# A change to a kernel

A Trainium2 kernel in raw Bass. Each change is traced through the code before it is run; then its result is given, and at the end why.

## The inputs

From the reference program:

~~~python
kernel_name = 'mk_conv_seq_d4_conv_nchw128_r2_38d5db'
~~~

The reference program's inputs, by name, type and shape:

~~~text
x: float32 [32, 64, 56, 56]
L0_conv_w1: float32 [64, 64, 3, 3]
L0_conv_gamma1: float32 [64]
L0_conv_beta1: float32 [64]
L0_conv_w2: float32 [64, 64, 3, 3]
L0_conv_gamma2: float32 [64]
L0_conv_beta2: float32 [64]
L1_conv_ln_g: float32 [64]
L1_conv_ln_b: float32 [64]
L1_conv_in_proj_w: float32 [64, 16]
L1_conv_conv_w: float32 [32, 4]
L1_conv_conv_b: float32 [32]
L1_conv_x_proj_w: float32 [33, 32]
L1_conv_dt_proj_w: float32 [32, 1]
L1_conv_dt_proj_b: float32 [32]
L1_conv_A_log: float32 [32, 16]
L1_conv_D: float32 [32]
L1_conv_out_proj_w: float32 [16, 32]
L2_conv_W1: float32 [32, 4, 64]
L2_conv_b1: float32 [32, 4]
L2_conv_W2: float32 [32, 4, 4, 3, 3]
L2_conv_b2: float32 [32, 4]
L2_conv_W3: float32 [32, 64, 4]
L2_conv_b3: float32 [32, 64]
L3_conv_k_td: float32 [9, 64, 64]
L3_conv_k_dt: float32 [9, 64, 64]
L3_conv_k_lr: float32 [9, 64, 64]
L3_conv_k_rl: float32 [9, 64, 64]
~~~

## The kernel

This version passes the check below. Parts that the changes do not touch are left out, as marked.

~~~python
from contextlib import ExitStack
import concourse.bass as bass
from concourse import mybir
ALU = mybir.AluOpType
ACT = mybir.ActivationFunctionType
F32 = mybir.dt.float32
BF16 = mybir.dt.bfloat16
F32R = mybir.dt.float32r
P = 128
C = 64
HC = 4
GR = 4
DI = 32
NS = 16
H = W = 56
HW = H * W
HALF = W // 2
PIX = H * HALF
KW = 9
# ... lines 20 to 42 stand in the diff
    at, out = 0, {}
    for name, n in pack:
# ... lines 45 to 47 left out
def build(nc, x, pack_a, pack_c, pack_p, pack_d, pack_s, out):
    N = x.shape[0]
    PAIRS = N // 2
    QT = 4
    QR = HALF // QT
    QN = QR * W
    T = 448
    TR = T // W
    KT = HW // T
    ST = 2 * KT
    UN = 4 * GR
    IMG = 8
    GROUPS = N // IMG
    GP = PAIRS // GROUPS
    SPAN = GP * ST
    TILES = PAIRS * ST
    RB = 8
    NB = H // RB
    BN = RB * HALF
    BLOCKS = NB * IMG
# ... lines 68 to 74 left out
    y2 = nc.dram_tensor("y2_nchw", (N, C, H, W), F32, kind="Internal").ap()
    copies = nc.dram_tensor("delta_copy", (2, P, T), F32, kind="Internal").ap()
    conv3 = nc.dram_tensor("conv3_pairs", (N, P, PIX), F32, kind="Internal").ap()
    x3 = nc.dram_tensor("x3_column_pairs", (N, P, H + 2, HALF + 1), F32, kind="Internal").ap()
    with ExitStack() as ctx:
        def sem(name):
            return ctx.enter_context(nc.semaphore(name))
        def sb(stack, name, shape, dt=F32):
            return stack.enter_context(nc.sbuf_tensor(name, shape, dt))
        ps = ctx.enter_context(nc.psum_tensor("ps", [P, 8, 512], F32))
# ... lines 85 to 93 left out
        with ExitStack() as m:
# ... lines 95 to 101 left out
            dlt = sb(m, "dlt", [P, 2, T])
# ... lines 103 to 109 stand in the diff
            lnx = sb(m, "lnx", [P, T])
# ... lines 111 to 132 left out
                hs = sb(states, "hs", [P, UN, T + 1])
# ... lines 134 to 147 left out
        pads_zeroed = sem("pads_zeroed")
        S = {n: sem("c_" + n) for n in (
# ... lines 150 to 156 left out
        spread_in = [sem(f"c_spread_in{i}") for i in range(SLOTS)]
        D = {n: sem("d_" + n) for n in (
# ... lines 159 to 164 stand in the diff
        img_stored = [sem(f"d_img_stored{i}") for i in range(IMG)]
# ... lines 166 to 169 left out
        def wps(name, i, n):
            a = cp[name][0] + i * n
            return wp[:, a:a + n]
        def wcs(name, i, n):
            a = cc[name][0] + i * n
            return wc[:, a:a + n]
# ... lines 176 to 201 left out
        def conv_dve(v, s, ready, i, b, last=False):
# ... lines 203 to 242 left out
        def rstd_act(a, s):
# ... lines 244 to 246 left out
            a.activation(col(8), col(14), ACT.Exp, scale=-0.5).then_inc(s["stat_rstd"], 1)
# ... lines 248 to 252 left out
        UB = [0, 1, 2, 0, 1, 2, 0, 1, 2, 3, 0, 1, 2, 3]
        assert len(UB) == ST
# ... lines 255 to 269 stand in the diff
                self.p, self.t, self.ahead = p, t, False
                self.tile = p * ST + t
                self.next = p * ST + (t + 1)
                self.next_u = UB[(t + 1) % ST]
# ... lines 274 to 312 stand in the diff
            elif back == "z":
                pe.wait_ge(S["sz_ready"], n + 2)
            else:
                pe.wait_ge(S[{"u": "u_ready", "dt": "d_relu"}[back]], n + 1)
        def tmp_pe(pe, st, name, emit):
            n, bank = st.tmp(name)
            wait_bank(pe, st, name)
            emit(ps[:, TMP_BANK + bank, 0:T]).then_inc(S["tmp_done"], 1)
        def conv_tap(pe, st, k):
# ... lines 322 to 338 stand in the diff
                    return pe.matmul(o, wdt[:, :], u[:, st.far_u, :], start=True, stop=True)
            elif name.startswith("bc"):
                def emit(o):
                    return pe.matmul(o, wcs("spread_bc", int(name[2:]), P), u[:, st.next_u, :], start=True, stop=True)
            elif name == "lnc":
                pe.wait_ge(S["x_relu"], st.ln + 1)
                def emit(o):
                    return pe.matmul(o, wcs("centre", 0, P), xres[:, :], start=True, stop=True)
            else:
                pe.wait_ge(S["squared"], st.ln + 1)
# ... lines 349 to 388 left out
        def ln_load(sp, st):
            if not (st.ahead and st.k == 0):
                sp.wait_ge(S["scaled"], st.ln)
            a = st.ln_k * T
            for dst, src in ((lnx, x), (lny, y2)):
                v = src.rearrange("(g n) c h w -> g (n c) (h w)", n=2)
                sp.dma_start(dst[:, :], v[st.ln_pair, :, a:a + T]).then_inc(S["ln_loaded"], 16)
        def ln_prescale(a, st):
            a.wait_ge(S["ln_loaded"], (st.ln + 1) * 32)
            a.activation(lny[:, :], lny[:, :], ACT.Identity, bias=col(SHIFT2), scale=col(SCALE2))\
                .then_inc(S["x_scaled"], 1)
        def ln_sum(g, st):
            g.wait_ge(S["x_scaled"], st.ln + 1)
            g.tensor_tensor(lny[:, :], lny[:, :], lnx[:, :], ALU.add).then_inc(S["x_summed"], 1)
        def ln_relu(a, st):
            a.wait_ge(S["x_summed"], st.ln + 1)
            if not (st.ahead and st.k == 0):
                a.wait_ge(S["centred"], st.ln)
            a.activation(xres[:, :], lny[:, :], ACT.Relu).then_inc(S["x_relu"], 1)
        def ln_scale(g, st):
            g.wait_ge(S["rstd"], st.ln + 1)
            g.tensor_tensor(xcen[:, :], xcen[:, :], lny[:, :], ALU.mult).then_inc(S["scaled"], 1)
        def ln_shift(a, st):
            a.wait_ge(S["scaled"], st.ln + 1)
            if not st.ahead:
                a.wait_ge(S["out_mm"], st.ln_out + 2)
            k = st.ln_k * T + 3
            a.activation(xn[:, k:k + T], xcen[:, :], ACT.Identity, bias=vec_c(1), scale=vec_c(0)).then_inc(S["xn_ready"], 1)
# ... lines 417 to 438 left out
            g.tensor_tensor(dlt[:, 1, :], dlt[:, 0, :], u[:, st.far_u, :], ALU.mult).then_inc(S["delta_u"], 1)
# ... lines 440 to 467 left out
                sp.wait_ge(S["exp_done"], st.tile * UN + 2)
            sp.wait_ge(S["delta"], st.next + 1)
            sp.dma_start(copies[st.par], dlt[:, 0, :]).then_inc(S["dlt_stored"], 16)
        def load_spread(sp, st, j, first=False):
            b, grp = j // GR, j % GR
            if j == 0:
                sp.wait_ge(S["dlt_stored"], st.tile * 16 + 16)
            if not first:
                sp.wait_ge(S["scan_done"], (st.tile - 1) * UN + (j + 9))
            lo = DI * grp + 8 * b
            src = copies[st.t % 2, lo:lo + 8].partition_broadcast(NS)
            sp.dma_start(da[:, j % SLOTS, :], src).then_inc(spread_in[j % SLOTS], 16)
        def unit(st, j):
            return (st, j) if j < UN else (Step(st.p, st.t + 1) if st.t + 1 < ST else Step(st.p + 1, 0), j - UN)
        def spread_du(pe, st, j):
            b, grp = j // GR, j % GR
            if j == 0:
                pe.wait_ge(S["stacked"], (st.tile + 1) * 192)
            pe.wait_ge(S["scan_done"], st.tile * UN + j + 5)
            pe.matmul(ps[:, DU_BANK + j % 4, 0:T], seld[0:96, b, :], stack[:, st.t % 2, grp, :],
                      start=True, stop=True).then_inc(S["du_spread"], 1)
        def decay(a, st, j):
            a.wait_ge(spread_in[j % SLOTS], st.tile * (UN // SLOTS * 16) + (j // SLOTS + 1) * 16)
            a.activation(da[:, j % SLOTS, :], da[:, j % SLOTS, :], ACT.Exp, scale=nega[:, j:j + 1])\
                .then_inc(S["exp_done"], 1)
        def drive(v, st, j):
            n = st.tile * UN + j
            v.wait_ge(S["du_spread"], n + 2)
            if j == 0:
                v.wait_ge(S["bc_ready"], st.tile * 2 + 1)
            du = ps[:, DU_BANK + j % 4, 0:T]
            v.tensor_tensor(du, du, bsp[:, st.t % 2, 0, :], ALU.mult).then_inc(S["dbu_done"], 1)
# ... lines 500 to 546 left out
        def store(sp, tile, par, img, k):
            sp.wait_ge(S["out_evac"], tile * 2 + 5)
            sp.dma_start(x3[img, :, 1 + k * TR:1 + (k + 1) * TR, :], otile[:, par, :, :]).then_inc(S[f"out_stored{par}"], 16)
        def ended(p, t):
# ... lines 551 to 553 left out
            before = p * KT + (t // 2 if par else (t - 1) // 2)
# ... lines 555 to 558 left out
        STEPS = 220
        def direction(m):
            return 0 if m < 56 else 1 if m < 112 else 2 if m < 167 else 3
        def position(m):
            return {0: m, 1: 110 - m, 2: m - 111, 3: 221 - m}[direction(m)]
        def mms_before(m):
# ... lines 565 to 588 stand in the diff
                work[slot] += PE_US[e[0]]
                return slot
            steps = [m for m in range(1, 222) if m != 111]
            for g in range(GROUPS - 1):
                first = (g + 1) * SPAN * UN + STEPS_FROM
                room = SPAN * UN - STEPS_FROM - 18
                before = 0
# ... lines 596 to 612 stand in the diff
                if m == 111:
                    continue
                out.append(("step", GROUPS - 1, m))
                if blocks and m % 8 == 4:
# ... lines 617 to 627 stand in the diff
            return R if g < LAST else R2
        def event_at(tile, j, late):
            return EV_AT.get(tile * UN + j - late)
        def wait_rows(e, g, k):
            if g < LAST:
                e.wait_ge(images_in, (g + 1) * IMG * 16)
            else:
                e.wait_ge(rows_in[k], 16)
# ... lines 636 to 654 stand in the diff
                for ab in range(2):
                    mm = pe.matmul(ps[:, bank, 0:BN], lw[:, ky * 2 + ab, :],
# ... lines 657 to 666 stand in the diff
                pe.wait_ge(D["copied"], G * COPIES + 2)
            else:
                if m == 112:
                    pe.wait_ge(D["copied"], G * COPIES + 86)
                pe.wait_ge(D["row"], G * STEPS + (mms_before(m) + 1))
            for s in range(KS):
# ... lines 673 to 679 stand in the diff
            if bank == TAIL_BANK:
# ... lines 681 to 685 left out
            v.tensor_tensor(dst, ps[:, bank, 0:BN],
                            bedge[:, 0 if k == 0 else 2 if k == NB - 1 else 1, :], ALU.add).then_inc(D["cv_evac"], 1)
        def keep_block(sp, g, b):
            k, i = b // IMG, b % IMG
            n = BLOCK_NO[(g, b)]
            sp.wait_ge(D["cv_evac"], n + 2)
            sp.dma_start(conv3[g * IMG + i, :, k * BN:(k + 1) * BN], staged[:, n % 2, :]).then_inc(staged_out[n % 2], 16)
# ... lines 693 to 766 left out
        def load_block(sp, g, b):
            k, i = b // IMG, b % IMG
            n, t = BLOCK_NO[(g, b)], tile_of(g, b)
            sp.wait_ge(S["out_stored0"], (t // 2 + 2) * 16)
            sp.wait_ge(S["out_stored1"], ((t + 1) // 2 + 2) * 16)
            sp.wait_ge(D["cv_done"], n + 1)
            sp.dma_start(xin[:, n % XIN, :, :], x3[g * IMG + i, :, k * RB:k * RB + RB + 2, :]).then_inc(xin_loaded[n % XIN], 16)
        def load_taps(sp, G, d):
            sp.wait_ge(D["row"], G * STEPS + (55 * d + 1))
            n = (d + 1) % 4
            sp.dma_start(ws[:, n % 2, :], pack_s[:, n * KS * P:(n + 1) * KS * P]).then_inc(ws_in[n % 2], 16)
        def middle(m):
            return m % 55 == 30 if m < 111 else (m - 1) % 55 == 30
        block = ctx.enter_context(nc.Block())
        @block.sync
        def _(sp):
            sp.dma_start(wa[:, :], pack_a).then_inc(wa_in, 16)
            sp.wait_ge(pads_zeroed, 1)
            def load_x(i, b):
                im = i * 2 + b
                rows = x[im].rearrange("c (r two) w -> c r two w", two=2)
                sp.dma_start(xpad[0:C, b, 1:HALF + 1, 1:W + 1], rows[:, :, 1, :]).then_inc(sa[f"in_loaded{b}"], 16)
                sp.dma_start(xpad[C:P, b, 0:HALF, 1:W + 1], rows[:, :, 0, :]).then_inc(sa[f"in_loaded{b}"], 16)
            load_x(0, 0)
            load_x(0, 1)
            sp.dma_start(wp[:, :], pack_p).then_inc(pack_in, 16)
# ... lines 793 to 809 stand in the diff
            with sp.Fori(0, PAIRS - 1) as i:
# ... lines 811 to 819 stand in the diff
            sp.wait_ge(S["ready"], 1)
            for j in range(4):
                load_spread(sp, Step(0, 0), j, first=True)
            for part in (1, 2):
# ... lines 824 to 829 stand in the diff
                    tile, ub, s, k, par, before, img = ended(p, t)
# ... lines 831 to 866 stand in the diff
                if kind == "block":
# ... lines 868 to 871 left out
        def _(pe):
# ... lines 873 to 893 left out
            for half in range(2):
# ... lines 895 to 897 left out
                mm = pe.matmul(ps[o, 7, 0:1], wd[:, cd["b3"][0]:cd["b3"][1]], wd[:, cd["ones"][0]:cd["ones"][1]],
                               start=False, stop=True)
            mm.then_inc(D["prep_mm"], 1)
            pe.matmul(ps[:, 0, 0:P], wps("dt_rows", 0, P)[0:HC, :], wps("dt_rows", 1, P)[0:HC, :],
# ... lines 902 to 908 stand in the diff
            pe_task(pe, st, "dt")
# ... lines 910 to 912 left out
                pe_task(pe, st, name)
# ... lines 914 to 920 stand in the diff
            pe.wait_ge(S["ready"], 1)
# ... lines 922 to 927 left out
            for p in range(PAIRS):
                for t in range(ST):
# ... lines 930 to 954 stand in the diff
            for kind, g, n in TAIL:
# ... lines 956 to 962 stand in the diff
            a.activation(signs[:, 0, :, :], wa[:, ca["conv1"][0]:ca["conv1"][1]].rearrange("p (t m) -> p t m", m=P),
# ... lines 964 to 972 left out
            for b in range(2):
                a.wait_ge(sa[f"stored{b}"], 16 * PAIRS + 16)
# ... lines 975 to 1005 left out
            a.activation(nega[:, :], wps("a_log", 0, UN), ACT.Exp).then_inc(S["prep"], 1)
# ... lines 1007 to 1045 left out
            for p in range(PAIRS):
                for t in range(ST):
# ... lines 1048 to 1055 stand in the diff
                                a.preload_act_table_set("natural_log_exp_and_others")
                            elif name.startswith("cast"):
                                cast_part(a, st, int(name[4]))
                            elif name == "evacuate":
                                evacuate(a, tile, par, before)
# ... lines 1061 to 1075 stand in the diff
                        g = FIRST_AT.get(st.tile * UN + j)
# ... lines 1077 to 1083 stand in the diff
            for i in range(IMG):
                for half in range(2):
# ... lines 1086 to 1096 left out
            for i in range(IMG):
                a.wait_ge(img_stored[i], GROUPS * 32)
        @block.vector
        def _(v):
# ... lines 1101 to 1114 left out
            batch_stats(v, sbm, 2, SCALE2, SHIFT2)
# ... lines 1116 to 1124 stand in the diff
            v.wait_ge(D["prep_mm"], 1)
            n = [0]
            def step(ins):
                n[0] += 1
                ins.then_inc(D["prep_v"], 1)
# ... lines 1130 to 1165 left out
            for i, lo_ in enumerate((0, RB, H - RB)):
# ... lines 1167 to 1172 stand in the diff
            v.sem_inc(S["exp_done"], 2)
# ... lines 1174 to 1182 left out
            for p in range(PAIRS):
                for t in range(ST):
# ... lines 1185 to 1208 stand in the diff
                else:
                    new_row(v, g, n)
        @block.gpsimd
        def _(g):
            g.memset(hs[:, :, :], 0.0).then_inc(D["zeroed"], 1)
# ... lines 1214 to 1230 left out
            for p in range(PAIRS):
                for t in range(ST):
                    st = Step(p, t)
# ... lines 1234 to 1249 stand in the diff
    cols, n = columns(layout)
# ... lines 1251 to 1270 left out
def lay_out(np, a):
# ... lines 1272 to 1274 left out
    pa = pack(np, {
        "conv1": pair_blocks(np, c1, 0), "conv2": pair_blocks(np, c2, 0),
        "halves": np.tile(eye / 2, (2, 2)),
        "vecs": np.concatenate([two(a[f"L0_conv_{n}"]) for n in ("gamma1", "beta1", "gamma2", "beta2")]
                               + [np.full((P, 1), EPS, np.float32)], 1)}, PACK_A)
# ... lines 1280 to 1299 stand in the diff
    sel_d = np.zeros((3, 4, HC, 2, 4, NS, HC, 2), np.float32)
# ... lines 1301 to 1307 left out
    block = np.zeros((2, C, 2, C), np.float32)
# ... lines 1309 to 1311 left out
    res = np.zeros((2, C, 2, C), np.float32)
# ... lines 1313 to 1320 stand in the diff
        "vecs": np.concatenate([two(a["L1_conv_ln_g"]), two(a["L1_conv_ln_b"]), four(a["L1_conv_conv_b"]),
# ... lines 1322 to 1328 left out
    pd = pack(np, {
        "w1b1": np.concatenate([a["L2_conv_W1"].reshape(P, C), a["L2_conv_b1"].reshape(P, 1)], 1),
        "w2": w2.reshape(P, 9 * P), "w3": a["L2_conv_W3"].transpose(0, 2, 1).reshape(P, C),
        "ident": np.tile(eye, (2, 1)), "b3": a["L2_conv_b3"], "ones": np.ones((P, 1), np.float32),
# ... lines 1333 to 1348 left out
~~~

## The check

Each version is built for the chip and then run in the instruction-level simulator with its race detector on. The run must end, and the outputs must be finite and agree with the reference within bounds. A version can fail by a data race, a semaphore race, a deadlock, NaN or inf, wrong values, a read of memory that it has not written, or a refusal by the build. The simulator fills memory that was never written with NaN and refuses most reads of bytes that still belong to an earlier tile.

## Change 1, to the kernel above

~~~diff
--- before.py
+++ after.py
@@ -20,23 +20,23 @@
 KS = 5
 PADS = 2
 EPS = 1e-5
-PE_AT = {0: ["tap0"], 1: ["last3", "tap1"], 2: ["tap2", "tap3"], 3: ["z"], 4: ["project"], 5: ["lnc"], 6: ["bc0"],
-         7: ["dt"], 8: ["sum0", "bc1"], 9: ["lnv"], 11: ["sum1"], 14: ["sum2"]}
+PE_AT = {0: ["tap0"], 1: ["last3"], 2: ["tap1"], 3: ["z"], 4: ["project"], 5: ["lnc"], 6: ["bc0"],
+         7: ["dt"], 8: ["sum0", "bc1"], 9: ["lnv"], 11: ["sum1"], 13: ["blk"], 14: ["sum2"]}
 PE_US = {"tap": 0.9, "las": 0.95, "pro": 1.1, "z": 0.9, "lnc": 0.95, "lnv": 0.95, "bc0": 0.9, "bc1": 0.9, "dt": 0.9,
-         "sum": 0.95, "spread": 0.2, "skip": 0.9, "block": 2.25, "step": 1.9}
+         "sum": 0.95, "blk": 2.25, "spread": 0.2, "skip": 0.9, "block": 2.25, "step": 1.9}
 ACT_AT = {0: ["prescale"], 4: ["relu", "cast0"], 5: ["silu", "u", "z", "exp"], 6: ["evacuate"], 7: ["lnc", "cast1"], 8: ["bc0"],
           9: ["dt"], 10: ["dt2", "bc1"], 11: ["lnv"], 15: ["shift", "clip"]}
 DVE_AT = {3: ["gate"]}
 POOL_AT = {1: ["add_x"], 4: ["rest0"], 7: ["rest1"], 10: ["delta_log"], 12: ["scale"], 15: ["delta_u"]}
-SP_AT = {2: ["copy"], 8: ["part0"], 11: ["part1"], 13: ["part2"], 14: ["store"]}
+SP_AT = {2: ["copy"], 8: ["part0"], 11: ["part1"], 10: ["pack"], 13: ["part2"], 14: ["store"]}
 LEAD = {"du": 3, "decay": 4, "drive": 1, "load": 11}
 SLOTS = 16
 TASKS = [{"tap0": "u"}.get(n, n) for j in range(16) for n in PE_AT.get(j, ())
-         if n[:2] in ("bc", "ln", "z", "dt") or n == "tap0"]
+         if n[:2] in ("bc", "ln", "z", "dt", "bl") or n == "tap0"]
 PACK_A = [("conv1", 6 * P), ("conv2", 6 * P), ("halves", P), ("vecs", 5)]
-PACK_C = [("gate_in", 2 * P), ("spread_bc", 2 * P), ("reduce_n", 4 * DI), ("skip", P), ("proj_out", C),
+PACK_C = [("gate_in", P), ("spread_bc", 2 * P), ("reduce_n", 4 * DI), ("skip", P), ("proj_out", C),
           ("residual", 2 * C), ("centre", P), ("average", P), ("vecs", 6)]
-PACK_P = [("conv_in", 2 * P), ("taps", 4 * P), ("select_d", 4 * P), ("dt_rows", 2 * P), ("a_log", 16)]
+PACK_P = [("conv_in", P), ("taps", 2 * P), ("select_d", 4 * P), ("dt_rows", 2 * P), ("a_log", 16)]
 PACK_D = [("w1b1", C + 1), ("w2", 9 * P), ("w3", C), ("ident", C), ("b3", C), ("ones", 1), ("b2", 1)]
 PACK_S = [("scan", 4 * KS * P)]
 def columns(pack):
@@ -103,7 +103,8 @@
             pv = sb(m, "pv", [P, 4, IMG, HALF + 2 * PADS])
             xn = sb(m, "xn", [P, 3 + HW])
             wc = sb(m, "wc", [P, ncc])
-            wtap = sb(m, "wtap", [P, 2, 4, P])
+            wtap = sb(m, "wtap", [P, 2, P])
+            xpack = sb(m, "xpack", [P, 2, T + 2])
             wdt = sb(m, "wdt", [P, P])
             nega = sb(m, "nega", [P, UN])
             seld = sb(m, "seld", [P, 4, P], BF16)
@@ -159,6 +160,7 @@
             "zeroed", "x3_zeroed", "prep_mm", "prep_v", "cv_done", "cv_evac", "mm", "row", "copied")}
         ws_in = [sem(f"d_ws_in{i}") for i in range(2)]
         xin_loaded = [sem(f"d_xin_loaded{i}") for i in range(XIN)]
+        packed = [sem(f"c_packed{i}") for i in range(2)]
         staged_out = [sem(f"d_staged_out{i}") for i in range(2)]
         images_in = sem("d_images_in")
         rows_in = [sem(f"d_rows_in{i}") for i in range(H // RB)]
@@ -255,15 +257,6 @@
         BC = ["bc0", "bc1"]
         AHEAD = [("lnc", 0), ("lnv", 0), ("u", 0), ("z", 0), ("dt", 0), ("lnc", 1), ("lnv", 1), ("bc0", 0), ("bc1", 0),
                  ("lnc", 2), ("lnv", 2), ("u", 1), ("z", 1), ("dt", 1)]
-        BASE = len(AHEAD)
-        AT = {}
-        for t in range(ST):
-            for name in TASKS:
-                if not name.startswith("ln") or t < 4 or t >= 11:
-                    AT[(t, name)] = len(AT)
-        ORDER = list(AT)
-        TMP = len(AT)
-        assert TMP % 2 == 0
         DU_BANK, SCNN_BANK, TMP_BANK, Y_BANK, O_BANK = 0, 4, 5, 7, 7
         class Step:
             def __init__(self, p, t):
@@ -274,39 +267,71 @@
                 self.par = (t + 1) % 2
                 ft = (t + 2) % ST
                 self.far = p * ST + (t + 2)
-                self.far_s, self.far_k, self.far_u = ft // KT, ft % KT, UB[ft]
-                self.far_xn = (p + (t + 2) // ST) * KT + ft % KT + 1
-                self.has_ln = t < 4 or t >= 11
-                self.ln = p * KT + (t + 3 if t < 4 else t - 4)
-                self.ln_k = t + 3 if t < 4 else t - 11
-                self.ln_pair = p if t < 4 else (p + 1) % PAIRS
+                self.far_u = UB[ft]
+                soon, late = (3 if p else 4), ST - 4
+                self.has_ln = t < soon or t >= late and p + 1 < PAIRS
+                self.ln_pair = p if t < soon else (p + 1) % PAIRS
+                self.ln_k = t + KT - soon if t < soon else t - late
+                self.ln = self.ln_pair * KT + self.ln_k
                 self.ln_out = self.tile
             def tmp(self, name):
-                i = AT[(self.t, name)]
-                return self.p * TMP + (i + BASE), (i + BASE) % 2
+                return TASK_DONE[(self.tile, name)], BANK_NO[(self.tile, name)] % 2
             def two_back(self, name):
-                i = AT[(self.t, name)] - 2
-                t, back = ORDER[i]
-                st = Step(self.p, t if i >= 0 else t - ST)
-                return back, st.next if back.startswith("bc") else st.ln if back.startswith("ln") else st.far
+                return TASK_LIST[BANK_NO[(self.tile, name)] - 2]
+        FAR = ("tap0", "tap1", "u", "z", "dt", "dt2", "delta_log", "clip", "delta_u")
+        NEXT = ("bc0", "bc1", "cast0", "cast1", "rest0", "rest1", "copy", "part0", "part1", "part2")
+        def stands(st, name):
+            if name in FAR:
+                return st.far < TILES
+            if name in NEXT:
+                return st.next < TILES
+            return st.has_ln or name not in ("lnc", "lnv", "prescale", "relu", "shift", "add_x", "scale")
         class Ahead:
             def __init__(self, k):
                 self.k, self.ahead = k, True
                 self.par, self.next, self.next_u = 0, 0, 0
-                self.far, self.far_s, self.far_k, self.far_u, self.far_xn = k, 0, k, UB[k], k + 1
+                self.far, self.far_u = k, UB[k]
                 self.ln, self.ln_k, self.ln_pair, self.ln_out = k, k, 0, 0
             def tmp(self, name):
                 i = AHEAD.index((name, self.k))
                 return i, i % 2
             def two_back(self, name):
                 i = AHEAD.index((name, self.k)) - 2
-                return AHEAD[i] if i >= 0 else None
+                return TASK_LIST[i] if i >= 0 else None
+        def tile_of(g, b):
+            k, i = b // IMG, b % IMG
+            return (g * GP + i // 2) * ST + i % 2 * KT + min(k + 1, KT - 1)
+        BLOCKS_LEFT = sorted(((g, b) for g in range(GROUPS) for b in range(BLOCKS)), key=lambda e: (tile_of(*e), e[1]))
+        BLOCK_NO = {e: n for n, e in enumerate(BLOCKS_LEFT)}
+        BLOCK_AT = {}
+        TASK_LIST = [(n, k) for n, k in AHEAD]
+        TASK_DONE, BANK_NO, Z_DONE, done = {}, {}, {k: AHEAD.index(("z", k)) + 1 for k in range(2)}, len(AHEAD)
+        for tile in range(TILES):
+            st = Step(tile // ST, tile % ST)
+            for name in TASKS:
+                if name == "blk":
+                    if not BLOCKS_LEFT or tile < tile_of(*BLOCKS_LEFT[0]) + 2:
+                        continue
+                    BLOCK_AT[tile] = BLOCKS_LEFT.pop(0)
+                    TASK_LIST.append((name, BLOCK_NO[BLOCK_AT[tile]]))
+                elif not stands(st, name):
+                    continue
+                else:
+                    TASK_LIST.append((name, st.next if name.startswith("bc") else st.ln if name.startswith("ln") else st.far))
+                BANK_NO[(tile, name)] = len(TASK_LIST) - 1
+                if name != "blk":
+                    TASK_DONE[(tile, name)] = done
+                    done += 1
+                    if name == "z":
+                        Z_DONE[st.far] = done
         def wait_bank(pe, st, name):
             back = st.two_back(name)
             if back is None:
                 return
             back, n = back
-            if back.startswith("bc"):
+            if back == "blk":
+                pe.wait_ge(D["cv_evac"], n + 2)
+            elif back.startswith("bc"):
                 pe.wait_ge(S["bc_ready"], n * 2 + int(back[2:]) + 1)
             elif back.startswith("ln"):
                 pe.wait_ge(S["squared" if back == "lnc" else "var_copied"], n + 1)
@@ -322,17 +347,23 @@
             n, bank = st.tmp("u")
             if k == 0:
                 wait_bank(pe, st, "u")
-                pe.wait_ge(S["xn_ready"], st.far_xn)
-            a = st.far_k * T + k
-            mm = pe.matmul(ps[:, TMP_BANK + bank, 0:T], wtap[:, st.far_s, k, :], xn[:, a:a + T],
-                           start=(k == 0), stop=(k == 3))
-            if k == 3:
+                pe.wait_ge(packed[st.far % 2], st.far // 2 * 32 + 32)
+            mm = pe.matmul(ps[:, TMP_BANK + bank, 0:T], wtap[:, k, :], xpack[:, st.far % 2, 2 * k:2 * k + T],
+                           start=(k == 0), stop=(k == 1))
+            if k == 1:
                 mm.then_inc(S["tmp_done"], 1)
+        def pack_pixels(sp, tile):
+            if tile >= 2:
+                sp.wait_ge(S["tmp_done"], Z_DONE[tile - 2])
+            s, k = tile % ST // KT, tile % KT
+            sp.wait_ge(S["xn_ready"], tile // ST * KT + k + 1)
+            for shift in range(2):
+                sp.dma_start(xpack[C * shift:C * shift + C, tile % 2, :],
+                             xn[C * s:C * s + C, k * T + shift:k * T + shift + T + 2]).then_inc(packed[tile % 2], 16)
         def pe_task(pe, st, name):
             if name == "z":
                 def emit(o):
-                    a = st.far_k * T + 3
-                    return pe.matmul(o, wcs("gate_in", st.far_s, P), xn[:, a:a + T], start=True, stop=True)
+                    return pe.matmul(o, wcs("gate_in", 0, P), xpack[:, st.far % 2, 2:T + 2], start=True, stop=True)
             elif name == "dt":
                 pe.wait_ge(S["u_ready"], st.far + 1)
                 def emit(o):
@@ -565,24 +596,22 @@
             return m - 1 if m < 112 else m - 2
         def last_of(d):
             return 55 * (d + 1)
-        LATE = {"dve": 2, "act": 6, "first": -3, "load": -8, "keep": 8}
+        LATE = {"dve": 2, "act": 6, "first": -3, "load": -8}
         FETCH, STEPS_FROM = 4 * UN, 6 * UN + 4
-        def tile_of(g, b):
-            k, i = b // IMG, b % IMG
-            return (g * GP + i // 2) * ST + i % 2 * KT + min(k + 1, KT - 1)
         def pe_work():
             out = []
-            for t in range(TILES):
+            for tile in range(TILES):
                 for j in range(UN):
                     us = PE_US["spread"]
                     for name in PE_AT.get(j, ()):
-                        if Step(0, t % ST).has_ln or not name.startswith("ln"):
+                        if name == "blk" and tile not in BLOCK_AT:
+                            continue
+                        if Step(tile // ST, tile % ST).has_ln or not name.startswith("ln"):
                             us += PE_US[name[:3]] + (PE_US["skip"] if name == "sum0" else 0)
                     out.append(us)
             return out
         def slots_of_events():
             work, at = pe_work(), {}
-            last = TILES * UN - 8
             def place(e, slots):
                 slot = min((n for n in slots if n not in at), key=lambda n: (work[n - 1] + 2 * work[n] + work[n + 1], n))
                 at[slot] = e
@@ -596,17 +625,10 @@
                 for n, m in enumerate(steps):
                     want = first + n * room // STEPS + (6 if m >= 112 else 0)
                     before = place(("step", g, m), range(max(before + 3, want - 1), max(before + 4, want + 2)))
-            tail = []
-            for g in range(GROUPS):
-                for b in sorted(range(BLOCKS), key=lambda b: (tile_of(g, b), b)):
-                    ready = (tile_of(g, b) + 2) * UN + 8
-                    if ready > last - 4:
-                        tail.append(("block", g, b))
-                    else:
-                        place(("block", g, b), range(ready, min(ready + 16, last)))
-            return at, tail
-        EV_AT, LEFT = slots_of_events()
-        assert all(b % IMG == IMG - 1 for _, _, b in LEFT)
+            return at
+        EV_AT = slots_of_events()
+        LEFT = [("block", g, b) for g, b in BLOCKS_LEFT]
+        assert all(g == GROUPS - 1 and b % IMG == IMG - 1 for _, g, b in LEFT)
         def tail_events():
             out, blocks = [], list(LEFT)
             for m in range(1, 222):
@@ -617,11 +639,8 @@
                     out.append(blocks.pop(0))
             return out
         TAIL = tail_events()
-        EVENTS = [EV_AT[n] for n in sorted(EV_AT)] + TAIL
-        assert len(EVENTS) == GROUPS * (BLOCKS + STEPS)
-        BLOCK_NO = {e[1:]: n for n, e in enumerate([e for e in EVENTS if e[0] == "block"])}
+        assert len(EV_AT) + len(TAIL) + len(BLOCK_AT) == GROUPS * (BLOCKS + STEPS)
         FIRST_AT = {n + LATE["first"]: e[1] for n, e in EV_AT.items() if e[0] == "step" and e[2] == 1}
-        PREVIOUS = dict(zip(EVENTS[1:], EVENTS))
         LAST = GROUPS - 1
         assert all(TAIL.index(e) < TAIL.index(("step", LAST, e[2] // IMG * RB - 3)) for e in LEFT)
         def image_of(g):
@@ -636,19 +655,8 @@
                 for event in LEFT:
                     if event[2] // IMG == k:
                         e.wait_ge(D["cv_evac"], BLOCK_NO[event[1:]] + 2)
-        def bank_free(pe, event):
-            before = PREVIOUS.get(event)
-            if before is None:
-                return
-            kind, g, n = before
-            if kind == "block":
-                pe.wait_ge(D["cv_evac"], BLOCK_NO[(g, n)] + 2)
-            else:
-                pe.wait_ge(D["row"], g * STEPS + mms_before(n) + 2)
-        def conv_block(pe, g, b, bank=SCNN_BANK):
+        def conv_block(pe, g, b, bank):
             n = BLOCK_NO[(g, b)]
-            if bank == SCNN_BANK:
-                bank_free(pe, ("block", g, b))
             pe.wait_ge(xin_loaded[n % XIN], n // XIN * 16 + 16)
             pe.wait_ge(D["cv_evac"], n + 1)
             for ky in range(3):
@@ -657,10 +665,8 @@
                                    xin[:, n % XIN, ky:ky + RB, ab:ab + HALF],
                                    start=(ky + ab == 0), stop=(ky + ab == 3))
             mm.then_inc(D["cv_done"], 1)
-        def conv_step(pe, G, m, alone=False):
+        def conv_step(pe, G, m):
             d = direction(m)
-            if not alone and PREVIOUS[("step", G, m)][0] == "block":
-                bank_free(pe, ("step", G, m))
             if m == last_of(d) - 54 + (d >= 2):
                 pe.wait_ge(ws_in[d % 2], G * 32 + (d // 2 * 16 + 16))
             if m == 1:
@@ -673,7 +679,7 @@
                 mm = pe.matmul(ps[:, SCNN_BANK, 0:IMG * HALF], ws[:, d % 2, s * P:(s + 1) * P],
                                pv[:, (m - 1) % 4, :, s:s + HALF], start=(s == 0), stop=(s == KS - 1))
             mm.then_inc(D["mm"], 1)
-        def block_out(v, g, b, bank=SCNN_BANK):
+        def block_out(v, g, b, bank):
             k, i = b // IMG, b % IMG
             n = BLOCK_NO[(g, b)]
             v.wait_ge(D["cv_done"], n + 1 + XIN)
@@ -793,17 +799,10 @@
             sp.dma_start(wd[:, :], pack_d).then_inc(pack_in, 16)
             sp.dma_start(wc[:, :], pack_c).then_inc(pack_in, 16)
             sp.dma_start(ws[:, 0, :], pack_s[:, 0:KS * P]).then_inc(ws_in[0], 16)
-            sp.wait_ge(D["zeroed"], 1)
-            blank = hs[:, :, :].rearrange("p n f -> p (n f)")
-            for rows in (0, H + 1):
-                sp.dma_start(x3[0:N, :, rows, :].rearrange("n p w -> p n w"),
-                             blank[:, 0:N * (HALF + 1)].rearrange("p (n w) -> p n w", w=HALF + 1))\
-                    .then_inc(D["x3_zeroed"], 16)
             with sp.Fori(0, PAIRS - 1) as i:
                 for b in range(2):
                     sp.wait_ge(sa["split"], i * 2 + (b + 1))
                     load_x(i + 1, b)
-            sp.wait_ge(D["x3_zeroed"], 32)
             barrier(sp, 1)
             sp.dma_start(yin[:, 0, :], y1[0]).then_inc(sbm["in_loaded0"], 16)
             sp.dma_start(yin[:, 1, :], y1[1]).then_inc(sbm["in_loaded1"], 16)
@@ -811,9 +810,18 @@
                 for b in range(2):
                     sp.wait_ge(sbm["padded"], i * 4 + (b + 1) * 2)
                     sp.dma_start(yin[:, b, :], y1[i * 2 + (2 + b)]).then_inc(sbm[f"in_loaded{b}"], 16)
+            sp.wait_ge(D["zeroed"], 1)
+            blank = hs[:, :, :].rearrange("p n f -> p (n f)")
+            for rows in (0, H + 1):
+                sp.dma_start(x3[0:N, :, rows, :].rearrange("n p w -> p n w"),
+                             blank[:, 0:N * (HALF + 1)].rearrange("p (n w) -> p n w", w=HALF + 1))\
+                    .then_inc(D["x3_zeroed"], 16)
             barrier(sp, 2)
-            for k in range(3):
-                ln_load(sp, Ahead(k))
+            ln_load(sp, Ahead(0))
+            ln_load(sp, Ahead(1))
+            pack_pixels(sp, 0)
+            ln_load(sp, Ahead(2))
+            pack_pixels(sp, 1)
             st = Ahead(0)
             copy_delta(sp, st)
             stack_part(sp, st, 0)
@@ -824,6 +832,8 @@
                 stack_part(sp, st, part)
             for j in range(4, LEAD["load"]):
                 load_spread(sp, Step(0, 0), j, first=True)
+            pack_pixels(sp, 2)
+            sp.wait_ge(D["x3_zeroed"], 32)
             for p in range(PAIRS):
                 for t in range(ST):
                     st = Step(p, t)
@@ -831,36 +841,34 @@
                     if st.has_ln:
                         ln_load(sp, st)
                     for j in range(UN):
-                        load_spread(sp, *unit(st, j + LEAD["load"]))
+                        if st.tile * UN + j + LEAD["load"] < TILES * UN:
+                            load_spread(sp, *unit(st, j + LEAD["load"]))
                         e = event_at(st.tile, j, LATE["load"])
-                        if e is not None:
-                            kind, g, n = e
-                            if kind == "block":
-                                load_block(sp, g, n)
-                            elif middle(n):
-                                load_taps(sp, g, direction(n))
-                        e = event_at(st.tile, j, LATE["keep"])
-                        if e is not None and e[0] == "block":
-                            keep_block(sp, e[1], e[2])
+                        if e is not None and middle(e[2]):
+                            load_taps(sp, e[1], direction(e[2]))
+                        if j == 5 and st.tile in BLOCK_AT:
+                            load_block(sp, *BLOCK_AT[st.tile])
+                        if j == 5 and st.tile - 1 in BLOCK_AT:
+                            keep_block(sp, *BLOCK_AT[st.tile - 1])
                         fetch = st.tile * UN + j - st.tile // SPAN * SPAN * UN - FETCH
                         if st.tile >= SPAN and fetch % 4 == 0 and 0 <= fetch < 4 * IMG:
                             fetch_image(sp, st.tile // SPAN - 1, fetch // 4)
                         for name in SP_AT.get(j, ()):
+                            if not stands(st, name):
+                                continue
                             if name == "copy":
                                 copy_delta(sp, st)
+                            elif name == "pack":
+                                if st.tile + 3 < TILES:
+                                    pack_pixels(sp, st.tile + 3)
                             elif name == "store":
                                 store(sp, tile, par, img, k)
                             else:
                                 stack_part(sp, st, int(name[4:]))
             tile, ub, s, k, par, before, img = ended(PAIRS, 0)
             store(sp, tile, par, N - 1, k)
-            for j in range(LEAD["load"]):
-                sp.wait_ge(spread_in[j], (PAIRS * ST + 1) * 16)
-            for n in range(TILES * UN - LATE["keep"], TILES * UN):
-                if n in EV_AT and EV_AT[n][0] == "block":
-                    keep_block(sp, EV_AT[n][1], EV_AT[n][2])
+            keep_block(sp, *BLOCK_AT[TILES - 1])
             sp.wait_ge(S["y_summed"], TILES * 4 + 4)
-            sp.wait_ge(S["exp_done"], TILES * UN + LEAD["decay"] + 2)
             for k in range(NB):
                 fetch_rows(sp, k)
             for kind, g, n in TAIL:
@@ -902,7 +910,7 @@
                       start=True, stop=True).then_inc(S["wdt_mm"], 1)
             pe_task(pe, st, "lnv")
             pe.wait_ge(S["wtap_ready"], 1)
-            for k in range(4):
+            for k in range(2):
                 conv_tap(pe, st, k)
             pe_task(pe, st, "z")
             pe.wait_ge(S["wtap_ready"], 2)
@@ -914,7 +922,7 @@
             for name in ("lnc", "lnv"):
                 pe_task(pe, Ahead(2), name)
             st = Ahead(1)
-            for k in range(4):
+            for k in range(2):
                 conv_tap(pe, st, k)
             pe_task(pe, st, "z")
             pe_task(pe, st, "dt")
@@ -930,25 +938,28 @@
                     st = Step(p, t)
                     tile, ub, s, k, par, before, img = ended(p, t)
                     for j in range(UN):
-                        spread_du(pe, *unit(st, j + LEAD["du"]))
+                        if st.tile * UN + j + LEAD["du"] < TILES * UN:
+                            spread_du(pe, *unit(st, j + LEAD["du"]))
                         for name in PE_AT.get(j, ()):
+                            if not stands(st, name):
+                                continue
                             if name == "project":
                                 project_out(pe, tile, s, k)
                             elif name == "last3":
                                 sum_states(pe, tile, 3)
                             elif name.startswith("sum"):
                                 sum_states(pe, st.tile, int(name[3:]), UB[t])
+                            elif name == "blk":
+                                if st.tile in BLOCK_AT:
+                                    wait_bank(pe, st, name)
+                                    conv_block(pe, *BLOCK_AT[st.tile], TMP_BANK + BANK_NO[(st.tile, name)] % 2)
                             elif name.startswith("tap"):
                                 conv_tap(pe, st, int(name[3:]))
-                            elif st.has_ln or not name.startswith("ln"):
+                            else:
                                 pe_task(pe, st, name)
                         e = event_at(st.tile, j, 0)
                         if e is not None:
-                            kind, g, n = e
-                            if kind == "block":
-                                conv_block(pe, g, n)
-                            else:
-                                conv_step(pe, g, n)
+                            conv_step(pe, e[1], e[2])
             tile, ub, s, k, par, before, img = ended(PAIRS, 0)
             sum_states(pe, tile, 3)
             project_out(pe, tile, s, k)
@@ -956,7 +967,7 @@
                 if kind == "block":
                     conv_block(pe, g, n, bank=TAIL_BANK)
                 else:
-                    conv_step(pe, g, n, alone=True)
+                    conv_step(pe, g, n)
         @block.scalar
         def _(a):
             a.wait_ge(wa_in, 16)
@@ -1048,8 +1059,11 @@
                     st = Step(p, t)
                     tile, ub, s, k, par, before, img = ended(p, t)
                     for j in range(UN):
-                        decay(a, *unit(st, j + LEAD["decay"]))
+                        if st.tile * UN + j + LEAD["decay"] < TILES * UN:
+                            decay(a, *unit(st, j + LEAD["decay"]))
                         for name in ACT_AT.get(j, ()):
+                            if not stands(st, name):
+                                continue
                             if name == "silu":
                                 a.preload_act_table_set("silu_and_others")
                             elif name == "exp":
@@ -1061,15 +1075,12 @@
                             elif name == "clip":
                                 delta_clip(a, st)
                             elif name == "prescale":
-                                if st.has_ln:
-                                    ln_prescale(a, st)
+                                ln_prescale(a, st)
                             elif name == "relu":
-                                if st.has_ln:
-                                    ln_relu(a, st)
+                                ln_relu(a, st)
                             elif name == "shift":
-                                if st.has_ln:
-                                    ln_shift(a, st)
-                            elif st.has_ln or not name.startswith("ln"):
+                                ln_shift(a, st)
+                            else:
                                 act_task(a, st, name)
                         if st.tile % SPAN == 0 and st.tile >= 2 * SPAN:
                             put_image(a, st.tile // SPAN - 2, j // 2, j % 2)
@@ -1077,7 +1088,7 @@
                         if g is not None:
                             first_row(a, g)
                         e = event_at(st.tile, j, LATE["act"])
-                        if e is not None and e[0] == "step":
+                        if e is not None:
                             keep_row(a, e[1], e[2])
             tile, ub, s, k, par, before, img = ended(PAIRS, 0)
             evacuate(a, tile, par, before)
@@ -1116,9 +1127,8 @@
             barrier(v, 2)
             v.memset(u[:, 3, :], 0.0)
             v.wait_ge(pack_in, 48)
-            for s in range(2):
-                for k in range(4):
-                    ins = v.tensor_tensor(wtap[:, s, k, :], wps("conv_in", s, P), wps("taps", k, P), ALU.mult)
+            for k in range(2):
+                v.tensor_tensor(wtap[:, k, :], wps("conv_in", 0, P), wps("taps", k, P), ALU.mult)
             v.tensor_copy(seld[:, :, :], wp[:, cp["select_d"][0]:cp["select_d"][1]].rearrange("p (b m) -> p b m", m=P))\
                 .then_inc(S["wtap_ready"], 1)
             v.memset(lw[:, :, :], 0.0)
@@ -1167,6 +1177,7 @@
                 ins = v.tensor_copy(bedge[:, i, :], bmap[:, lo_:lo_ + RB, :].rearrange("p h j -> p (h j)"))
                 step(ins)
             v.sem_inc(S["ready"], 1)
+            v.wait_ge(D["x3_zeroed"], 32)
             v.sem_inc(D["cv_done"], XIN)
             for name in ("cv_evac", "row", "copied"):
                 v.sem_inc(D[name], 1)
@@ -1185,24 +1196,20 @@
                     st = Step(p, t)
                     tile, ub, s, k, par, before, img = ended(p, t)
                     for j in range(UN):
-                        drive(v, *unit(st, j + LEAD["drive"]))
+                        if st.tile * UN + j + LEAD["drive"] < TILES * UN:
+                            drive(v, *unit(st, j + LEAD["drive"]))
                         scan(v, st, j)
                         for name in DVE_AT.get(j, ()):
                             if name == "gate":
                                 gate(v, tile, ub)
                         e = event_at(st.tile, j, LATE["dve"])
                         if e is not None:
-                            kind, g, n = e
-                            if kind == "block":
-                                block_out(v, g, n)
-                            else:
-                                new_row(v, g, n)
+                            new_row(v, e[1], e[2])
+                        if j == 15 and st.tile in BLOCK_AT:
+                            block_out(v, *BLOCK_AT[st.tile], TMP_BANK + BANK_NO[(st.tile, "blk")] % 2)
             tile, ub, s, k, par, before, img = ended(PAIRS, 0)
             gate(v, tile, ub)
             v.wait_ge(D["copied"], (GROUPS - 1) * COPIES + 1)
-            v.wait_ge(S["exp_done"], PAIRS * ST * UN + LEAD["decay"] + 2)
-            for j in range(LEAD["load"]):
-                v.wait_ge(spread_in[j], (PAIRS * ST + 1) * 16)
             for kind, g, n in TAIL:
                 if kind == "block":
                     block_out(v, g, n, bank=TAIL_BANK)
@@ -1234,16 +1241,16 @@
                     for j in range(UN):
                         times_c(g, st, j)
                         for name in POOL_AT.get(j, ()):
+                            if not stands(st, name):
+                                continue
                             if name == "delta_log":
                                 delta_log(g, st)
                             elif name.startswith("rest"):
                                 rest_of(g, st, int(name[4]))
                             elif name == "add_x":
-                                if st.has_ln:
-                                    ln_sum(g, st)
+                                ln_sum(g, st)
                             elif name == "scale":
-                                if st.has_ln:
-                                    ln_scale(g, st)
+                                ln_scale(g, st)
                             else:
                                 delta_times_u(g, st)
 def pack(np, parts, layout):
@@ -1280,20 +1287,20 @@
     ip = a["L1_conv_in_proj_w"]
     cm = C // HC
     by_group = lambda v: v.reshape((GR, 4, 2) + v.shape[1:])
-    conv_in, gate_in = (np.zeros((2, HC, cm, 2, GR, 4, HC, 2), np.float32) for _ in range(2))
+    conv_in, gate_in = (np.zeros((HC, cm, GR, 4, HC, 2), np.float32) for _ in range(2))
     out_w = np.zeros((GR, 4, HC, 2, HC, cm), np.float32)
     bc = np.zeros((GR, 4, HC, 2, 2, NS, HC, 2), np.float32)
     dtr = np.zeros((HC, 2, GR, 4, HC, 2), np.float32)
     xp = a["L1_conv_x_proj_w"]
     for c in range(HC):
-        for s in range(2):
-            conv_in[s, c, :, s, :, :, c] = by_group(ip[:DI]).transpose(3, 0, 1, 2)
-            gate_in[s, c, :, s, :, :, c] = by_group(ip[DI:]).transpose(3, 0, 1, 2)
+        conv_in[c, :, :, :, c] = by_group(ip[:DI]).transpose(3, 0, 1, 2)
+        gate_in[c, :, :, :, c] = by_group(ip[DI:]).transpose(3, 0, 1, 2)
         out_w[:, :, c, :, c, :] = by_group(np.ascontiguousarray(a["L1_conv_out_proj_w"].T))
         for i in range(2):
             bc[:, :, c, :, i, :, c] = by_group(np.ascontiguousarray(xp[1 + NS * i:1 + NS * (i + 1)].T))[..., None]
         dtr[c, 0, :, :, c] = by_group(xp[0])
         dtr[c, 1, :, :, c] = by_group(a["L1_conv_dt_proj_w"][:, 0])
+    conv_in, gate_in = conv_in.reshape(C, P), gate_in.reshape(C, P)
     place = lambda v: np.broadcast_to(by_group(v)[:, :, None], (GR, 4, HC, 2) + v.shape[1:]).reshape((P,) + v.shape[1:])
     four = lambda v: place(v)[:, None]
     red = np.zeros((NS, HC, 2, 4, 4, HC, 2), np.float32)
@@ -1313,8 +1320,8 @@
     for s in range(2):
         res[s, :, s] = eye
     state = {
-        "conv_in": conv_in.reshape(P, 2 * P), "gate_in": gate_in.reshape(P, 2 * P),
-        "taps": np.broadcast_to(place(a["L1_conv_conv_w"]).T.reshape(1, 4 * P), (P, 4 * P)),
+        "conv_in": np.tile(conv_in, (2, 1)), "gate_in": np.concatenate([np.zeros_like(gate_in), gate_in]),
+        "taps": np.repeat(place(a["L1_conv_conv_w"]).T.reshape(2, 2, P), C, axis=1).transpose(1, 0, 2).reshape(P, 2 * P),
         "skip": np.diag(place(a["L1_conv_D"])), "spread_bc": bc.reshape(P, 2 * P), "select_d": sel_d.reshape(96, 4 * P), "reduce_n": red.reshape(P, 4 * DI),
         "proj_out": out_w.reshape(P, C), "residual": res.reshape(P, 2 * C),
         "centre": np.eye(P, dtype=np.float32) - mean, "average": mean, "dt_rows": dtr.reshape(HC, 2 * P),
~~~

### Trace

1. Hunks in order.
- Tables: PE_AT loses tap2/tap3 and gains "blk" at 13; SP_AT gains "pack" at 10; pack widths shrink.
- Buffers: wtap [P,2,P], new xpack [P,2,T+2], new semaphores packed[0..1].
- Step/Ahead: `soon`/`late`, `stands`, TASK_LIST, TASK_DONE, BANK_NO, Z_DONE, BLOCK_AT, and a blk case in wait_bank.
- conv_tap and z read xpack; pack_pixels is new.
- Events: steps only; blocks take banks 5/6 instead of 4; bank_free is removed.
- SP: x3 border zeroing moves before barrier 2; packs are added; load/keep of blocks sit at j=5.
- PE/ACT/DVE/Pool: run-ahead past the end is dropped, `stands` guards are added, and the final drains are removed.
- Host packing: conv_in, gate_in and taps are rebuilt.

2. Constants: KT=7, ST=14, T=448, UN=16, SPAN=56, BLOCKS=56. Space: xpack adds 3600 bytes, wtap gives back 3072 and wc 512, and wp gives back 1536. The total does not meaningfully grow. Two more semaphores are requested; the full count is not printed.

3. Arithmetic of the packed convolution. Lower half column j holds xn[kT+j], upper half xn[kT+1+j]. Matmul k starts at 2k, so the lower half gives tap 2k and the upper gives 2k+1. Columns reach 2+448 = T+2, inside the buffer. taps is (4,P)→(2,2,P), repeated to (2,128,P), transposed to (128,2,P): row shift*64+c of block k carries tap 2k+shift. conv_in is tiled twice. gate_in has zeros below, and the upper half at column 2 is xn[kT+3+j], the old operand. conv_in[c,:,:,:,c] has shape (16,4,4,2), the same as the transposed by_group. Values agree.

4. packed counts. Each pack adds 2×16. Tap of far waits `far // 2 * 32 + 32`: far 0 gives 32, far 2 gives 64, far 3 gives 64 on packed[1]. Could a later pack fill an earlier count? Pack n+2 first waits tmp_done ≥ Z_DONE[n], and z of n follows taps that waited for the full count of n. Only PE increments tmp_done, so both the count and the overwrite of xpack are ordered. Z_DONE[0]=4 and Z_DONE[1]=13 match AHEAD.

5. Does the DMA read xn after it is written? Pack waits `xn_ready` ≥ pair*7+k+1, and reads up to kT+451, the last column written by shift k. The first three columns need an earlier zeroing whose line is left out. The printed DVE lines right after barrier 2 show no such write, and SP packs only after that barrier.

6. LN schedule. Pair 0: ahead 0..2, then t=0..3 gives ln 3..6. t=10..13 gives 7..10; pair 1, t=0..2 gives 11..13. The count is continuous, and the last pair's late part is skipped. Is xn overwritten too soon, now that region k is written at t=10+k? Its last packs are tiles 7+k and 8+k, whose taps ran at steps 5+k and 6+k after waiting packed. `out_mm` ≥ tile+2, taken with the passing code's counting, puts PE beyond project of the current step. The chain DMA → packed → PE → out_mm → ACT orders it.

7. Deadlock question: SP at step 0, j=10 packs tile 3, needing xn_ready ≥ 4, which ACT gives only at step 0, j=15. SP has not yet issued part1/part2, so PE stops at j=13 on stacked. Does shift need anything behind that? ACT decay at j=15 is unit 19, loaded by SP at j=8. shift needs scale (Pool j=12), which needs lnv (PE j=9) and scan 12; drive 13 needs spread 13, issued by PE at j=10. project is PE j=4. DVE stops only at drive of unit 16, after scan 14. No printed wait in the chain reaches SP beyond j=10. The same holds for steps 1..3; from step 11 on the shift is one step earlier than its pack (ln 7 at step 10, pack 14 at step 11). It stalls but proceeds.

8. Prologue. pack 0 needs shift 0, and the loads for Ahead(1) need only scaled ≥ 1. PE taps 0 then go; lnc1/lnv1 follow and free shift 1 for pack 1. pack 2 needs xn_ready 3 and tmp_done 4, after spreads 0..10 are issued. Step 0's tap finds packed[0]=64. No cycle is visible.

9. Task banks. BANK_NO starts at 14 and counts blk; TASK_DONE counts only tmp_done incrementers. With ln the list is u,z,lnc,bc0,dt,bc1,lnv,blk. blk waits bc1's bc_ready; the next z waits blk through `D["cv_evac"], n + 2`. Each bank waits on its user two places before. At TILES-1 only blk stands, two back being bc1 of TILES-2: bc_ready is met. DVE's read of a bank at j=15 therefore cannot meet a PE write there.

10. Block schedule. In each image base, tile_of offsets are 1,2,3,4,5,6,6; service at +2 gives offsets 3..9, and the next image starts at 10. The first is tile 3. For the last image four are served, at TILES-4..TILES-1, leaving k=4,5,6 with b%8=7, so the assertion holds and BLOCK_AT[TILES-1] exists. Tail pops at m=4,12,20, before steps 29,37,45. Total count is consistent.

11. Block semaphores. load waits cv_done ≥ n+1 with the XIN preload: block n−XIN is done. conv waits cv_evac ≥ n+1, block_out waits cv_done ≥ n+1+XIN, and keep at the next tile j=5 waits n+2. Except at the last step, SP at that point has already required scan 0 of that step, after DVE's previous j=15. No circular wait. Group g's last keep is at span+3 and fetch starts at span+4, so program order is right; the fetch body is left out.

12. Bank 4 after bank_free goes. Steps with m≠1 wait `row` of the predecessor. m=1 waits copied ≥ G*COPIES+2, which covers the prior group's copies, themselves after its rows. Ordered as far as printed.

13. x3 zeroing moved. The DMAs read hs after D["zeroed"]; the first scan follows DVE's `v.wait_ge(D["x3_zeroed"], 32)`, and SP waits before any load_block. Stores touch rows 1..56, zeroing rows 0 and 57. Whether another buffer shares hs's bytes in the batch-norm phase is decided in left-out lines.

14. Removed drains. No run-ahead load, decay, drive or spread is issued past TILES*UN now, so the dropped exp_done and spread_in waits cover nothing. SP's y_summed wait follows all scans. At the last tiles, `stands` skips producer and consumer together: tap/u/z/dt with FAR, bc/cast/rest/copy/part with NEXT.

15. Weighing: no printed line fails. The residual risks are the hs region read later than before and the unseen zeroing of xn's head. The riskiest new access is the DMA rewrite of xpack under PE reads, closed by `sp.wait_ge(S["tmp_done"], Z_DONE[tile - 2])`. The forecast is that the version passes.

Verdict before the run: it passes the check (chance of passing: 77 in 100).

### Result

The version passed the check. It also gave the right result on a Trainium2 chip.

## Why change 1 passed

A near version deadlocked:

~~~text
DeadlockException: Deadlock detected!
simulate(): machine quiescent with 9 timeline(s) still parked — deadlock:
  The program has branches, so an instruction said to be still to come may never run.
  Core 0: SP is stuck at I-14795 (DMACopy, kernel.py:353): c_xn_ready (Sem149) is 112 and must be >= 113. Everything found on this core that adds to it has run; ACT I-60833 (Activation, kernel.py:439) is the last in program order.
[cut]
~~~

From that version to this one (the hunks that bear on the fault; 9 others are left out):

~~~diff
--- before.py
+++ after.py
@@ -279,4 +279,12 @@
             def two_back(self, name):
                 return TASK_LIST[BANK_NO[(self.tile, name)] - 2]
+        FAR = ("tap0", "tap1", "u", "z", "dt", "dt2", "delta_log", "clip", "delta_u")
+        NEXT = ("bc0", "bc1", "cast0", "cast1", "rest0", "rest1", "copy", "part0", "part1", "part2")
+        def stands(st, name):
+            if name in FAR:
+                return st.far < TILES
+            if name in NEXT:
+                return st.next < TILES
+            return st.has_ln or name not in ("lnc", "lnv", "prescale", "relu", "shift", "add_x", "scale")
         class Ahead:
             def __init__(self, k):
@@ -307,5 +315,5 @@
                     BLOCK_AT[tile] = BLOCKS_LEFT.pop(0)
                     TASK_LIST.append((name, BLOCK_NO[BLOCK_AT[tile]]))
-                elif name.startswith("ln") and not st.has_ln:
+                elif not stands(st, name):
                     continue
                 else:
@@ -846,8 +855,11 @@
                             fetch_image(sp, st.tile // SPAN - 1, fetch // 4)
                         for name in SP_AT.get(j, ()):
+                            if not stands(st, name):
+                                continue
                             if name == "copy":
                                 copy_delta(sp, st)
                             elif name == "pack":
-                                pack_pixels(sp, st.tile + 3)
+                                if st.tile + 3 < TILES:
+                                    pack_pixels(sp, st.tile + 3)
                             elif name == "store":
                                 store(sp, tile, par, img, k)
@@ -930,6 +939,9 @@
                     tile, ub, s, k, par, before, img = ended(p, t)
                     for j in range(UN):
-                        spread_du(pe, *unit(st, j + LEAD["du"]))
+                        if st.tile * UN + j + LEAD["du"] < TILES * UN:
+                            spread_du(pe, *unit(st, j + LEAD["du"]))
                         for name in PE_AT.get(j, ()):
+                            if not stands(st, name):
+                                continue
                             if name == "project":
                                 project_out(pe, tile, s, k)
~~~

The easiest place to break is the run-ahead at the end. The last pair's late layer-norm work is dropped by `self.has_ln = t < soon or t >= late and p + 1 < PAIRS`, so `xn_ready` stops at 7 per pair. The message's 112 fits 16 pairs, hence `TILES` 224.

`pack_pixels` of tile 224 would wait for 224//14\*7 + 0 + 1 = 113. The near version issued it at tile 221 by an unguarded `pack_pixels(sp, st.tile + 3)`; its run stops SP at exactly 112 against 113, with every addition found already run. The message does not name the tile, but the arithmetic fits only this call. `if st.tile + 3 < TILES:` makes 223 the last pack, and it needs 112.

Dropping that pack alone would move the stall: the tap for tile 224 waits `packed[0]` ≥ 3616, while packs of the 112 even tiles give 3584 (not run). `stands` skips tap, u, z and dt where `st.far < TILES` fails, on every queue that uses it and in the building of `TASK_LIST`, so bank numbers and `tmp_done` counts still match what is issued.

The rule comes from the code and the message: a wait must ask for no more than the increments issued.

The trace in hindsight. The forecast was right. Step 14 decided the end of the loop by pairing skipped producers with skipped consumers, but it leaves out the pack: it lists "load, decay, drive or spread" and the tasks under FAR and NEXT. It never tests the guard on `pack_pixels(sp, st.tile + 3)` nor forms 113 against 112; step 6 had noted the skipped late part without linking it. Step 5 is false: "reads up to kT+451"; the upper slice of T+2 columns from kT+1 ends at kT+450, which is the last column shift k writes.
Steps 5, 6, 12 and 13 rest partly on left-out lines: the zeroed head of `xn`, the `out_mm` and `copied` counts, and the bytes of `hs`. The pass, on simulator and chip, gives no sign of a fault in any of them.

To carry over. When a change drops the last iteration's producers, compute the highest count each run-ahead consumer still waits for, including newly added DMAs, and compare it with the total increments issued.
